# A change to a kernel

A Trainium2 kernel in raw Bass. Each change is traced through the code before it is run; then its result is given, and at the end why.

## The inputs

The reference program's inputs, by name, type and shape:

~~~text
L0_attn_x: float32 [4, 1024, 256]
L0_attn_Wqkvg: float32 [1024, 256]
L0_attn_bqkvg: float32 [1024]
L0_attn_wave_frequency: float32 [16]
L0_attn_wave_damping: float32 [16]
L0_attn_wave_phase: float32 [16]
L0_attn_field_coupling: float32 [16, 16]
L0_attn_Wout: float32 [256, 256]
L0_attn_bout: float32 [256]
L0_ffn_w_gate: float32 [704, 256]
L0_ffn_w_up: float32 [704, 256]
L0_ffn_w_down: float32 [256, 704]
L1_attn_w_qkv: float32 [256, 768]
L1_attn_w_out: float32 [256, 256]
L1_attn_b_out: float32 [256]
L1_ffn_Wr: float32 [256, 8]
L1_ffn_Wg: float32 [8, 256, 512]
L1_ffn_Wu: float32 [8, 256, 512]
L1_ffn_Wd: float32 [8, 512, 256]
L1_ffn_Sg: float32 [256, 512]
L1_ffn_Su: float32 [256, 512]
L1_ffn_Sd: float32 [512, 256]
~~~

## The kernel

This version passes the check below. Parts that the changes do not touch are left out, as marked.

~~~python
import concourse.bass as bass
from concourse import mybir
from contextlib import ExitStack
F32 = mybir.dt.float32
F32R = mybir.dt.float32r
BF16, F16 = mybir.dt.bfloat16, mybir.dt.float16
U32, U16 = mybir.dt.uint32, mybir.dt.uint16
ALU = mybir.AluOpType
ACT = mybir.ActivationFunctionType
AX = mybir.AxisListType
P = 128
B, N, D = 4, 1024, 256
# ... lines 13 to 16 left out
NCH = T // 512
# ... lines 18 to 41 left out
GROUPS = ((DIRECT, 8),) + tuple((i, min(i + 4, NE)) for i in range(8, NE, 4))
# ... lines 43 to 45 left out
AHEAD = 2
# ... lines 47 to 56 left out
XB, HB = 2 * D // BLK, 2 * FF // BLK
# ... lines 58 to 60 left out
def live(u, first, end):
    return not isinstance(u, int) or first <= u < end
def halves(c, h):
    return c // 2 * 3 + h if isinstance(c, int) else (c - h) + (c - h) // 2 + h
def build(nc, cst, xT, x, wqkvgT, wave_cols, bias_cols, coupling_rows, woutT, bout, wgu_rows, wd_rows, wqk_T, wo_rows, bo, wr, experts, out):
    ctx = ExitStack()
    with ctx:
# ... lines 68 to 193 left out
        inner = [nc.alloc_sbuf_tensor_at(f"inner{c}", [P, 4, CH], F32, offset=base + place["at"] - 8 * 1024 * (3 - c)) for c in range(AHEAD)]
# ... lines 195 to 322 left out
        def _(act):
# ... lines 324 to 371 left out
            for i, (table, turns) in enumerate(TABLES):
# ... lines 373 to 390 left out
            def normalise(b):
                act.wait_ge(rs_done, b + 1)
                for i in range(TB):
                    last_ = act.activation(X[:, b * TB + i], X[:, b * TB + i], ACT.Identity, scale=rstd[:, i:i + 1], bias=nmr[:, i:i + 1])
                last_.then_inc(ln_done, 1)
            for b in range(1, B):
                batch(b, (b - 1) % 2)
                if b > 1:
                    normalise(b - 2)
            wave(B - 1, (B - 1) % 2)
            normalise(B - 2)
# ... lines 402 to 419 left out
            normalise(B - 1)
# ... lines 421 to 433 left out
            def normalise(v, par):
                act.wait_ge(b_rs, v + 1)
                for i in range(2):
                    last_ = act.activation(X[:, 2 * v + i], X[:, 2 * v + i], ACT.Identity, scale=brs[:, par, i:i + 1], bias=bnm[:, par, i:i + 1])
                last_.then_inc(b_ln, 1)
            def step(u, par):
                if live(u, 3, NP + 3):
                    h_high(2 * u - 5, 1)
                if live(u, 4, NP + 4):
                    normalise(u - 4, par)
# ... lines 444 to 506 left out
            normalise(NP - 4, 0)
            h_size(NP - 1, 1)
            h_high(NT - 4, 0)
            fold_high()
            h_high(NT - 3, 1)
            normalise(NP - 3, 1)
            h_high(NT - 2, 0)
            y_high(0, 0)
            h_high(NT - 1, 1)
            x_high(1, 1)
            normalise(NP - 2, 0)
            act.preload_act_table(ACT.Exp)
            z_high(0, 0)
            normalise(NP - 1, 1)
            def rows_copied(c):
                act.wait_ge(d_rt, c + 1)
                wait(act, d_xlo, c - RX + 1)
                bank = c % 2 * 4
                act.activation(rx[:, c % RX], PS[:, bank:bank + 2], ACT.Copy).then_inc(d_rx, 1)
            def step_chunk(c, h):
                if live(c, 0, NCH):
                    exponentials(c, 0)
                if live(c, -2, NCH - 2):
                    x_high(c + 2, h)
                if live(c, 0, NCH):
                    exponentials(c, 1)
                if live(c, -1, NCH - 1):
                    y_high(c + 1, 1 - h)
                if live(c, 0, NCH):
                    p_high(c)
                if live(c, -1, NCH - 1):
                    z_high(c + 1, 1 - h)
                if isinstance(c, int) and c == NCH - 1:
                    rows_copied(0)
                    rows_copied(1)
                if isinstance(c, int) and c == NCH:
                    for n in range(2, 5):
                        rows_copied(n)
                if live(c, 1, NCH + 1):
                    normalise_chunk(c - 1, 1 - h)
            for c in range(2):
                step_chunk(c, c % 2)
            act.wait_ge(d_raw, 32)
            act.activation(hi_of[2], raw_of[2][:], ACT.Copy).then_inc(d_shi, 1)
            with act.Fori(1, B - 1) as b:
                for h in range(2):
                    step_chunk(2 * b + h, h)
            act.activation(SWh[:], shared_raw[:], ACT.Copy).then_inc(d_shi, 1)
            for c in range(NCH - 2, NCH + 1):
                step_chunk(c, c % 2)
            def x_high(n, h, rows):
                act.activation(DTh[:, h], rows, ACT.Copy).then_inc(d_xhi, 1)
            def x_high_late(n):
                act.wait_ge(d_lx, 16 * (n - AHEAD + 1))
                x_high(n, n % 2, late_rows[:])
            def load_rows(n):
                act.dma_start(late_rows[:], XTD[n]).then_inc(d_lx, 16)
            for n in range(AHEAD):
                x_high(n, n, rx[:, n])
            for c in range(5, NCH - 1):
                rows_copied(c)
            act.wait_ge(d_raw, 48)
            act.activation(hi_of[0], raw_of[0][:], ACT.Copy).then_inc(d_shi, 1)
            rows_copied(NCH - 1)
            act.wait_ge(d_max, 1)
            act.activation(sco[:], sco[:], ACT.Exp).then_inc(d_exp, 1)
            act.preload_act_table(ACT.Silu)
            act.wait_ge(xt_kept, 16 * (NCH - AHEAD))
            for n in range(4 * AHEAD):
                act.wait_ge(d_gu, n + 1)
                wait(act, d_hb, n - 1)
                act.activation(gs[:, n % 2], PS[:, 2 + 2 * (n % 2)], ACT.Silu).then_inc(d_si, 1)
            def normalise(c, first, end):
                act.wait_ge(d_rs, c + 1)
                for i in range(first, end):
                    last_ = act.activation(X[:, 4 * c + i], X[:, 4 * c + i], ACT.Identity, scale=rstd4[:, c, i:i + 1], bias=nmr4[:, c, i:i + 1])
                if end == 4 or c == NCH - 1:
                    last_.then_inc(d_ln, 1)
            def shared(c, chunks=((), (), (), ())):
                for j in range(4):
                    n = 4 * c + j
# ... lines 588 to 599 stand in the diff
                if c < NCH - 1:
                    x_high_late(c + 1)
            def x_high_e(i, h):
                act.wait_ge(e_t, i + 1)
                wait(act, e_gu, i - 1)
                act.activation(xeh[:, h].rearrange("p a c -> p (a c)"), PS[:, h, 0:D], ACT.Copy).then_inc(e_xhi, 1)
            def silu_e(i, h):
                act.wait_ge(e_gu, i + 1)
                wait(act, e_hb, i - 1)
                act.activation(gs[:, h], PS[:, 2], ACT.Silu).then_inc(e_si, 1)
            def h_high_e(i, h):
                act.wait_ge(e_ht, i + 1)
                wait(act, e_dn, i - 1)
                act.activation(heh[:, h].rearrange("p a c -> p (a c)"), PS[:, 4 + h], ACT.Copy).then_inc(e_hhi, 1)
            def rows(i, h):
                act.dma_start(xe[:, h], XS[bass.ds(i * P, P)]).then_inc(d_xe[h], 16)
            def tile(i, h, groups=None, first=False, final=False):
                if not first:
                    h_high_e(i - 1, 1 - h)
                silu_e(i, h)
                if not final:
                    x_high_e(i + 1, 1 - h)
                    if not isinstance(i, int) or DIRECT <= i + 3 < NE:
                        if groups is not None:
                            act.wait_ge(d_rows, 16 * groups)
                        rows(i + 3, 1 - h)
            x_high_e(0, 0)
            tile(0, 0, first=True)
            for i in range(1, 5):
                tile(i, i % 2, groups=1 if i == 3 else None)
            with act.Fori(0, NE // 4 - 2) as g:
                for i in range(5, 9):
                    tile(4 * g + i, i % 2, groups=g + 2 if i == 5 else None)
            act.wait_ge(d_rows, 16 * len(GROUPS))
            load_rows(AHEAD)
            for i in range(4 * (NE // 4) - 3, NE):
                tile(i, i % 2, final=i == NE - 1)
# ... lines 637 to 648 stand in the diff
            pool.memset(zrow[:], 0.0)
            def split_low(b, h):
                pool.wait_ge(x_hi, 2 * b + h + 1)
                pool.tensor_tensor(xl[:, h], xraw[:, h], xh[:, h].bitcast(F32), ALU.subtract).then_inc(x_lo, 1)
            split_low(0, 0)
            split_low(0, 1)
            pool.wait_ge(ld_c, 16)
            pool.wait_ge(dve_s, 2)
            pool.tensor_tensor(cpe[:], cpe[:], cs[:, 2].unsqueeze(2).to_broadcast([P, KD, HEADS]), ALU.mult)
            pool.drain()
            for m in range(KD):
                pool.tensor_tensor(QG[:, m, 1, CH:CH + D].rearrange("p (j d) -> p j d", d=HD),
                                   cpe[:, m].unsqueeze(2).to_broadcast([P, HEADS, HD]),
                                   C[:, C_CHAN:C_CHAN + HD].unsqueeze(1).to_broadcast([P, HEADS, HD]),
                                   ALU.mult).then_inc(mix_set, 1)
            def inverse_deviation(b):
                pool.wait_ge(mv_done, b + 1)
                wait(pool, ln_done, b)
                pool.tensor_tensor(rstd[:], mv[:, :, 1], C[:, C_EPS:C_EPS + TB], ALU.add)
                pool.tensor_tensor(nmr[:], zrow[:, 0:TB], mv[:, :, 0], ALU.subtract)
                pool.drain()
                pool.tensor_tensor(rstd[:], rstd[:], C[:, C_HALF:C_HALF + TB], ALU.pow)
                pool.drain()
                pool.tensor_tensor(nmr[:], nmr[:], rstd[:], ALU.mult).then_inc(rs_done, 1)
            split_low(1, 0)
            for m in range(KD):
                pool.wait_ge(act_s, 14 + m)
                pool.tensor_tensor(Wv[:, 0, m, 0:CH], Wv[:, 0, m, 0:CH], cosB[:, m], ALU.mult).then_inc(kernel_set, 1)
            split_low(1, 1)
            with pool.Fori(1, B - 1) as b:
                for h in range(2):
                    split_low(b + 1, h)
                inverse_deviation(b - 1)
            inverse_deviation(B - 2)
            def dequantise(dst, x_, s_, n, done):
                pool.tensor_tensor(dst.rearrange("p (b e) -> p b e", e=BLK), x_.rearrange("p (b e) -> p b e", e=BLK),
                                   s_.unsqueeze(2).to_broadcast([P, n // BLK, BLK]), ALU.mult).then_inc(done, 1)
            def x_grid(u, par):
                pool.wait_ge(xq_a, u + 1)
                wait(pool, xt, u)
                dequantise(bq[:], bx[:, par], qsc[:, par, 0:XB], 2 * D, xq_b)
            def dequantise_weights(g):
                pool.wait_ge(q_grid, g + 1)
                dequantise(wrow[:, g], wq1[g % 2][:], wsc[:, g % 2], 2 * FFP, wq_b)
            dequantise_weights(0)
            dequantise_weights(1)
            x_grid(0, 0)
            inverse_deviation(B - 1)
            pool.wait_ge(ln_done, B)
            pool.memset(hq[:, :, :, FF:], 0.0)
            def h_grid(v, par):
                pool.wait_ge(q_grid, v + 4)
                wait(pool, ht, 2 * v - 2)
                for i in range(2):
                    half = slice(i * FF, (i + 1) * FF)
                    dequantise(hq[:, par, i, 0:FF], hx[:, par, half],
                               qsc[:, 1 - par, XB + i * FF // BLK:XB + (i + 1) * FF // BLK], FF, hq_b)
            def deviation(v, par):
                pool.wait_ge(b_mv, v + 1)
                wait(pool, b_ln, v - 1)
                pool.tensor_tensor(brs[:, par], bmv[:, par, :, 1], C[:, C_EPS:C_EPS + 2], ALU.add)
                pool.tensor_tensor(bnm[:, par], zrow[:, 0:2], bmv[:, par, :, 0], ALU.subtract)
                pool.drain()
                pool.tensor_tensor(brs[:, par], brs[:, par], C[:, C_HALF:C_HALF + 2], ALU.pow)
                pool.drain()
                pool.tensor_tensor(bnm[:, par], bnm[:, par], brs[:, par], ALU.mult).then_inc(b_rs, 1)
            def step(u, par):
                if live(u, -1, NP - 2):
                    x_grid(u + 2, par)
                if live(u, 3, NP + 3):
                    deviation(u - 3, 1 - par)
                if live(u, 1, NP + 1):
                    h_grid(u - 1, 1 - par)
            step(-1, 1)
            dequantise_weights(2)
            for u in range(4):
                step(u, u % 2)
            with pool.Fori(2, NP // 2 - 1) as r:
                step(2 * r, 0)
                step(2 * r + 1, 1)
# ... lines 729 to 768 left out
                pool.tensor_tensor(lo, raw, hi.bitcast(F32), ALU.subtract).then_inc(w_ready, 1)
            def split_part(e, n):
                place_, half, cols = (e + 2) % SLOTS, n % 2, slice(n // 2 * 2 * D, (n // 2 + 1) * 2 * D)
                hi, lo, raw = (t[:, cols].rearrange("p (n d) -> p n d", d=D) for t in (hi_of[place_], lo_of[place_], raw_of[place_]))
                if half == 0:
                    pool.tensor_tensor(hi, raw, zrow[:, :].unsqueeze(1).to_broadcast([P, 2, D]), ALU.add).then_inc(high_part, 1)
                else:
                    pool.wait_ge(high_part, PARTS // 2 * (e - 2) + n // 2 + 1)
                    last_ = pool.tensor_tensor(lo, raw, hi.bitcast(F32), ALU.subtract)
                    if n == PARTS - 1:
                        last_.then_inc(w_ready, 1)
            def fetch(out_, i, done):
                pool.indirect_dma_start(out=out_, out_offset=None, in_=XD,
                                        in_offset=bass.IndirectOffsetOnAxis(ap=token_of[:, i:i + 1], axis=0)).then_inc(done, 16)
            def keep(g):
                first, end = GROUPS[g]
                pool.wait_ge(d_stage[g % 2], 16 * sum(GROUPS[n][1] - GROUPS[n][0] for n in range(g % 2, g + 1, 2)))
                wait(pool, d_rows, 16 * g)
                pool.dma_start(XS[first * P:end * P].rearrange("(n p) d -> p n d", p=P), stages[g % STAGES][:, 0:end - first]).then_inc(d_rows, 16)
            def gather_tokens(first, end, split=None, part=0, every_=2):
                for g in range(first, end):
                    if g >= STAGES:
                        pool.wait_ge(d_rows, 16 * (g - STAGES + 1))
                    for n, i in enumerate(range(*GROUPS[g])):
                        fetch(stages[g % STAGES][:, n], i, d_stage[g % 2])
                        if split is not None and n % every_ == every_ - 1:
                            split_part(split, part)
                            part += 1
                    if g > 0:
                        keep(g - 1)
            def load_expert(e):
                if e >= SLOTS:
                    used = pool.value_load(cum_tiles[0:1, e - SLOTS:e - SLOTS + 1], min_val=1, max_val=NE)
                    pool.wait_ge(e_dn, used)
                    pool.tensor_tensor(freed[:], zrow[:, 0:4], zrow[:, 0:4], ALU.add)
                pool.dma_start(raw_of[(e + 2) % SLOTS][:], experts[e]).then_inc(d_raw2, 16)
            def loaded(e):
                pool.wait_ge(d_raw2, 16 * (e - 1))
                split_expert(e)
            pool.wait_ge(x_kept, 16 * NCH)
            pool.wait_ge(d_token_of, 1)
            for i in range(DIRECT):
                if i >= 2:
                    pool.wait_ge((d_row0, d_row1)[i % 2], 16 * (i // 2))
                fetch(xe[:, i] if i < 2 else xd[:, i - 2], i, (d_row0, d_row1)[i % 2])
            load_expert(2)
            gather_tokens(0, 2)
            pool.wait_ge(d_dn, 2 * AHEAD)
            pool.wait_ge(d_raw2, 16)
            gather_tokens(2, 8, split=2)
            gather_tokens(8, 9)
            load_expert(3)
            gather_tokens(9, 10)
            pool.wait_ge(d_raw2, 16 * 2)
            gather_tokens(10, 12, split=3, every_=1)
            gather_tokens(12, 14, split=3, part=8)
            gather_tokens(14, len(GROUPS))
            load_expert(4)
            keep(len(GROUPS) - 1)
            loaded(4)
            for e in range(5, E):
                load_expert(e)
                loaded(e)
            def gather(c):
                for t in range(4):
                    for j in range(2):
                        pool.indirect_dma_start(out=gathered[c][:, j, t], out_offset=None, in_=YS,
                                                in_offset=bass.IndirectOffsetOnAxis(ap=pos[:, j, 4 * c + t:4 * c + t + 1], axis=0)
                                                ).then_inc(d_gr[c], 16)
                        pool.tensor_tensor(pause[:, 4 * c + t, j], zrow[:, 0:28], zrow[:, 0:28], ALU.add)
            def deviation4(n, first, end):
                pool.wait_ge(d_mv, end)
                chunks = slice(first, end)
                eps, half = (C[:, at:at + 4].unsqueeze(1).to_broadcast([P, end - first, 4]) for at in (C_EPS, C_HALF))
                zeros = zrow[:, 0:4].unsqueeze(1).to_broadcast([P, end - first, 4])
                pool.tensor_tensor(rstd4[:, chunks], mv4[:, chunks, :, 1], eps, ALU.add)
                pool.tensor_tensor(nmr4[:, chunks], zeros, mv4[:, chunks, :, 0], ALU.subtract).then_inc(p_dev, 1)
                pool.wait_ge(p_dev, 2 * n + 1)
                pool.tensor_tensor(rstd4[:, chunks], rstd4[:, chunks], half, ALU.pow).then_inc(p_dev, 1)
                pool.wait_ge(p_dev, 2 * n + 2)
# ... lines 849 to 860 stand in the diff
            dve.tensor_reduce(cs[:, 0], cpl[:], AX.X, ALU.max, negate=True).then_inc(dve_s, 1)
            dve.wait_ge(ld_wc, 32)
            dve.tensor_scalar(sm[:, 6], wc[:, 0], 0.15915494309189535, None, ALU.mult)
            dve.tensor_scalar(sm[:, 7], wc[:, 2], 0.15915494309189535, None, ALU.mult)
            dve.tensor_scalar(nbc[:], bc[:, 6:8], 0.5, None, ALU.mult)
            dve.memset(sm[:, 14], 0.25)
            dve.memset(sm[:, 15], 0.0)
            dve.drain()
            dve.tensor_scalar(sm[:, 4].bitcast(U32), sm[:, 6].bitcast(U32), 0xFFFFF000, None, ALU.bitwise_and)
            dve.tensor_scalar(sm[:, 13], sm[:, 7], ROUND, ROUND, ALU.add, ALU.subtract)
            dve.drain()
            dve.tensor_tensor(sm[:, 5], sm[:, 6], sm[:, 4], ALU.subtract)
            dve.tensor_tensor(sm[:, 17], sm[:, 7], sm[:, 13], ALU.subtract)
            dve.drain()
            dve.tensor_scalar(sm[:, 16], sm[:, 17], 0.25, None, ALU.add)
            dve.drain()
            for i in range(4):
                dve.tensor_scalar(sm[:, PHASE[i]], sm[:, 14 + i], TWO_PI, None, ALU.mult)
            for k in range(KD):
                dve.wait_ge(wq_hi, k + 1)
                dve.tensor_tensor(WQl[:, k], wraw[:, k], WQh[:, k].bitcast(F32), ALU.subtract).then_inc(wq_lo, 1)
            dve.wait_ge(act_s, 2)
            dve.reciprocal(cs[:, 2], cs[:, 1]).then_inc(dve_s, 1)
            dve.wait_ge(ld_c, 16)
            iota = C[:, C_IOTA:C_IOTA + CH]
            for m in range(KD):
                dve.tensor_scalar(F1[:, m], iota, sm[:, 4, m:m + 1], None, ALU.mult)
                dve.tensor_scalar(F2[:, m], iota, sm[:, 5, m:m + 1], None, ALU.mult)
            dve.drain()
            dve.tensor_scalar(S1[:], F1[:], ROUND, ROUND, ALU.add, ALU.subtract)
            dve.tensor_scalar(S2[:], F2[:], ROUND, ROUND, ALU.add, ALU.subtract)
            dve.drain()
            dve.tensor_tensor(F1[:], F1[:], S1[:], ALU.subtract)
            dve.tensor_tensor(F2[:], F2[:], S2[:], ALU.subtract)
            dve.drain()
            dve.tensor_tensor(Wv[:, 0, :, 0:CH], F1[:], F2[:], ALU.add)
            dve.drain()
            for i, (table, turns) in enumerate(TABLES):
                for m in range(KD):
                    dve.tensor_scalar(turns[:, m], Wv[:, 0, m, 0:CH], sm[:, 14 + i, m:m + 1], ROUND, ALU.add, ALU.add)
                dve.drain()
                dve.scalar_tensor_tensor(turns[:, 0:KD], turns[:, 0:KD], ROUND, Wv[:, 0, :, 0:CH], ALU.subtract, ALU.subtract).then_inc(turns_done, 1)
            dve.wait_ge(ld_wo, 32)
            dve.tensor_copy(onr[:], C[0:2, C_ONE:C_ONE + P])
            dve.tensor_copy(obr[:, 1], ob[:])
            dve.drain()
            dve.tensor_tensor(obr[:, 0], ob[:], obr[:, 1].bitcast(F32), ALU.subtract)
            dve.drain()
            dve.tensor_copy(obr[0:1, 0], ob[0:1, :]).then_inc(ob_rows, 1)
            def queries(c):
                for m in range(KD):
                    dve.wait_ge(act_q, KD * c + m + 1)
                    dve.scalar_tensor_tensor(qf[:, m], eq[:, m], 1.0, rq[:, m], ALU.min, ALU.add).then_inc(dve_a, 1)
            def keys(c):
                for m in range(KD):
                    dve.wait_ge(act_k, KD * c + m + 1)
                    dve.scalar_tensor_tensor(kf[:, m], ek[:, m], 1.0, rk[:, m], ALU.min, ALU.add).then_inc(dve_a, 1)
            def half(b, par, h):
                c = 2 * b + h
                tok = slice(h * CH, (h + 1) * CH)
                if h == 0:
                    queries(c)
                    keys(c)
                else:
                    keys(c)
                    queries(c)
                dve.drain()
                for m in range(KD):
                    dve.wait_ge(act_g, KD * c + m + 1)
                    dve.scalar_tensor_tensor(QG[:, m, par, tok], eg[:, m], 1.0, qf[:, m], ALU.add, ALU.mult).then_inc(dve_a, 1)
                for m in range(KD):
                    dve.wait_ge(proj, 8 * c + ORDER[h].index(6 + m) + 1)
                    if h == 0:
                        dve.scalar_tensor_tensor(DEP[:, m], PS[:, 6 + m], bc[:, 4 + m:5 + m], kf[:, m],
                                                 ALU.add, ALU.mult).then_inc(dve_v, 1)
                    else:
                        dve.scalar_tensor_tensor(kf[:, m], PS[:, 6 + m], bc[:, 4 + m:5 + m], kf[:, m],
                                                 ALU.add, ALU.mult, accum_out=dsum[:, m, 0:1]).then_inc(dve_v, 1)
                dve.drain()
            half(0, 0, 0)
# ... lines 941 to 1104 left out
            def step(u, par):
# ... lines 1106 to 1111 left out
                if has_x or has_h:
                    part = slice(0 if has_x else XB, XB + HB if has_h else XB)
                    scales(qsc[:, par, part], qinv[:, part])
# ... lines 1115 to 1256 left out
            for n in range(AHEAD):
# ... lines 1258 to 1278 left out
            for j, (oh, top) in enumerate(((oh1, rt[2]), (oh2, rt[3]))):
# ... lines 1280 to 1289 left out
                if j == 0:
                    dve.scalar_tensor_tensor(sco[:], oh[:], -2.0, sco[:], ALU.mult, ALU.add)
                    dve.wait_ge(xt_kept, 16 * (NCH - AHEAD))
# ... lines 1293 to 1325 left out
                              C[:, C_IOTA:C_IOTA + NE + 1].unsqueeze(2).to_broadcast([P, NE + 1, E]), ALU.is_le)
            hidden(1, 0)
            dve.drain()
            dve.tensor_scalar(r8[3][:], r8[3][:], float(P), None, ALU.mult)
            dve.tensor_reduce(past[:], bigt[:], AX.X, ALU.add)
            dve.drain()
            dve.tensor_tensor(slot[:], slot[:], every(r8[3][:]), ALU.add)
            dve.drain()
            for j, oh in enumerate((oh1, oh2)):
                dve.tensor_tensor(tmp[:], slot[:], oh[:], ALU.mult)
                dve.drain()
                dve.tensor_reduce(posf[:, :, j], tmp[:], AX.X, ALU.add)
                dve.drain()
            dve.tensor_copy(pos[:], posf[:].rearrange("p t j -> p j t"))
            dve.tensor_scalar(tilef[:], posf[:], 1.0 / P, 0.5 / P - 0.5, ALU.mult, ALU.add)
            hidden(1, 1)
            dve.drain()
            dve.tensor_scalar(tile_of[:].rearrange("p t j d -> p (t j) d"), twice(tilef[:]), ROUND, ROUND, ALU.add, ALU.subtract)
            dve.drain()
            dve.scalar_tensor_tensor(row_of[:].rearrange("p t j d -> p (t j) d"), tile_of[:].rearrange("p t j d -> p (t j) d"), -float(P),
                                     twice(posf[:]), ALU.mult, ALU.add)
            each_tile = in_tile[:].rearrange("p t j (n d) -> p (t j) n d", d=2)
            dve.tensor_tensor(each_tile, pairs(columns[:, 0:NE + 1], 2 * NT), doubled(tile_of[:], (NE + 1) // 2), ALU.is_equal)
            hidden(1, 2)
            dve.drain()
            dve.tensor_tensor(each_tile, each_tile, doubled(tokens[:].rearrange("p t (j d) -> p t j d", d=2), (NE + 1) // 2),
                              ALU.mult).then_inc(d_tile, 1)
            def added(c):
                for w in range(2):
                    dve.wait_ge(d_dn, 2 * c + w + 1)
                    rows = X[:, 4 * c + 2 * w:4 * c + 2 * w + 2]
                    src = PS[:, (4 if c == 1 else 6) + w].rearrange("p (t d) -> p t d", d=D)
                    dve.tensor_tensor(rows, src, rows, ALU.add).then_inc(d_add, 1)
            dve.wait_ge(x_kept, 16 * NCH)
            for q in range(4):
                dve.tensor_tensor(in_row[:, 8 * q:8 * q + 8].rearrange("p t j (n d) -> p (t j) n d", d=2), pairs(columns[:], 16),
                                  doubled(row_of[:, 8 * q:8 * q + 8], P // 2), ALU.is_equal).then_inc(d_row, 1)
                if q == 0:
                    hidden(1, 3)
            dve.tensor_scalar(past[:], past[:], float(E - 1), None, ALU.min)
            dve.drain()
            dve.tensor_scalar(third[:], past[:], 1.0 / SLOTS, 1.0 / SLOTS, ALU.mult, ALU.add)
            dve.drain()
            dve.tensor_scalar(third[:], third[:], ROUND, ROUND, ALU.add, ALU.subtract)
            dve.drain()
            dve.tensor_scalar(past[:], past[:], float(E + 1), 2.0 * E, ALU.mult, ALU.add)
            dve.drain()
            dve.scalar_tensor_tensor(of_tile[:], third[:], -float(SLOTS * E), past[:], ALU.mult, ALU.add)
            dve.wait_ge(d_table, 1)
            dve.tensor_scalar(token_of[:], PS[:, 0, 0:NE], float(TOKEN_0), None, ALU.add).then_inc(d_token_of, 1)
            added(0)
            def gated(c, part):
                if part == 0:
                    dve.wait_ge(d_gr[c], 16 * 8)
                dve.drain()
                for t in range(2 * (part % 2), 2 * (part % 2) + 2):
                    at = 4 * c + t
                    dve.scalar_tensor_tensor(X[:, at], gathered[c][:, part // 2, t], gate[:, part // 2, at:at + 1], X[:, at], ALU.mult, ALU.add)
            def statistics(c):
                h = c % 2 * 4
                dve.drain()
                for i in range(4):
                    dve.bn_stats(st6[:, h + i], X[:, 4 * c + i])
                dve.drain()
                for i in range(4):
                    last_ = dve.bn_aggr(mv4[:, c, i], st6[:, h + i])
                last_.then_inc(d_mv, 1)
            def shared(c, parts=((), (), (), ()), done=()):
                for j in range(4):
                    n = 4 * c + j
                    dve.wait_ge(d_si, n + 1)
                    wait(dve, d_hhi, n - 1 - 4 * AHEAD)
                    dve.tensor_tensor(hb[:, j % 2], PS[:, 3 + 2 * (j % 2)], gs[:, j % 2], ALU.mult).then_inc(d_hb, 1)
                    for piece in parts[j][:1]:
                        gated(*piece)
                    dve.wait_ge(d_hhi, n + 1 - 4 * AHEAD)
                    dve.tensor_tensor(Hl[:, j], hb[:, j % 2], Hh[:, j].bitcast(F32), ALU.subtract).then_inc(d_hlo, 1)
                    for piece in parts[j][1:]:
                        gated(*piece)
                if c < NCH - 1:
# ... lines 1406 to 1411 stand in the diff
                dve.tensor_tensor(xel[:, h].rearrange("p a c -> p (a c)"), PS[:, h, 0:D],
                                  xeh[:, h].rearrange("p a c -> p (a c)").bitcast(F32), ALU.subtract).then_inc(e_xlo, 1)
            def hidden_e(i, h):
                dve.wait_ge(e_si, i + 1)
                wait(dve, e_ht, i - 1)
                dve.tensor_tensor(hb[:, h], PS[:, 3], gs[:, h], ALU.mult).then_inc(e_hb, 1)
            def h_low_e(i, h):
                dve.wait_ge(e_hhi, i + 1)
                dve.tensor_tensor(hel[:, h].rearrange("p a c -> p (a c)"), PS[:, 4 + h],
                                  heh[:, h].rearrange("p a c -> p (a c)").bitcast(F32), ALU.subtract).then_inc(e_hlo, 1)
            def y_out(i, h):
                dve.wait_ge(e_dn, i + 1)
                if not isinstance(i, int) or i >= 2:
                    dve.wait_ge(e_st[h], 8 * (i - h))
                dve.tensor_copy(ye[:, h], PS[:, 6 + h, 0:D]).then_inc(e_y, 1)
            def tile(i, h, first=False, final=False):
                if not first:
                    h_low_e(i - 1, 1 - h)
                hidden_e(i, h)
                if not final:
                    x_low_e(i + 1, 1 - h)
                if not first:
                    y_out(i - 1, 1 - h)
            x_low_e(0, 0)
            added(1)
            tile(0, 0, first=True)
            tile(1, 1)
            tile(2, 0)
            with dve.Fori(1, (NE - 5) // 2) as r:
                tile(2 * r + 1, 1)
                tile(2 * r + 2, 0)
            for i in range(NE - 4, NE):
                tile(i, i % 2, final=i == NE - 1)
                if i == NE - 3:
                    x_low_late(AHEAD)
            h_low_e(NE - 1, 0)
            y_out(NE - 1, 0)
            dve.wait_ge(d_rows, 16 * len(GROUPS))
            shared(2)
# ... lines 1451 to 1458 stand in the diff
                at = 4 * (NCH - 1) + i
                last_ = dve.tensor_scalar(X[:, at], X[:, at], rstd4[:, NCH - 1, i:i + 1], nmr4[:, NCH - 1, i:i + 1], ALU.mult, ALU.add)
            last_.then_inc(d_last, 1)
        @block.tensor
        def _(pe):
            def three(out_, wh, wl, vh, vl, first, last_):
                pe.matmul(out_, wh, vh, start=first, stop=False)
                pe.matmul(out_, wh, vl, start=False, stop=False)
                return pe.matmul(out_, wl, vh, start=False, stop=last_)
            def project(b, h):
                c = 2 * b + h
                pe.wait_ge(x_lo, c + 1)
                for j in ORDER[h]:
                    o = COLUMN[j]
                    if j < 6:
                        wait(pe, (act_q, act_g, act_k)[j // 2], KD * (c - 1) + j % 2 + 1)
                    else:
                        wait(pe, dve_v, KD * (c - 1) + j - 5)
                    if h == 1 and j < 2:
                        wait(pe, wave0, KD * (b - 1) + j + 1)
                    if h == 0 and 2 <= j < 6:
                        wait(pe, ln_sum, TB // 2 * (b - 1))
                    for k in range(KD):
                        mm = three(PS[:, j], WQh[:, k, o * P:(o + 1) * P], WQl[:, k, o * P:(o + 1) * P],
                                   xh[:, h, k], xl[:, h, k], k == 0, k == KD - 1)
                    mm.then_inc(proj, 1)
            def couple(b, c):
                pe.wait_ge(mix_scaled, KD)
                pe.wait_ge(y_sum, b + 1)
                for m in range(KD):
                    pe.wait_ge(act_q, KD * c + m + 1)
                    for k in range(KD):
                        mm = pe.matmul(PS[:, m], MC[:, k, m * P:(m + 1) * P], Y[:, k], start=k == 0, stop=k == KD - 1)
                    mm.then_inc(coup, 1)
            def out_project(b, c):
                pe.wait_ge(ob_rows, 1)
                pe.wait_ge(act_g, KD * (c + 1))
                pe.wait_ge(act_k, KD * (c + 1))
                for i in range(TB // 2):
                    pe.matmul(PS[:, 2 + i].rearrange("p (t d) -> p t d", d=D), onr[:], obr[:, 0].unsqueeze(1).to_broadcast([2, 2, D]),
                              start=True, stop=False)
                pe.wait_ge(w_tail, KD * (b + 1))
                for i in range(TB):
                    for k in range(KD):
                        mm = pe.matmul(PS[:, 2 + i // 2, (i % 2) * D:(i % 2 + 1) * D], Wv[:, b % 2, k, i * P:(i + 1) * P], woraw[:, k],
                                       start=False, stop=k == KD - 1 and i % 2 == 1)
                    mm.then_inc(oproj, 1)
            pe.wait_ge(wq_lo, KD)
            project(0, 0)
            pe.wait_ge(ld_c, 16)
            pe.wait_ge(mix_set, KD)
            for k in range(KD):
                pe.wait_ge(act_q, k + 1)
                for m in range(KD):
                    t = pe.transpose(PS[:, k, m * P:(m + 1) * P], QG[:, m, 1, CH + k * P:CH + (k + 1) * P], ident)
                t.then_inc(pe_s, 1)
            pe.wait_ge(act_s, 5)
            project(0, 1)
            for b in range(1, B):
                project(b, 0)
                couple(b - 1, 2 * b)
                project(b, 1)
                out_project(b - 1, 2 * b + 1)
            couple(B - 1, 2 * B - 1)
            pe.wait_ge(ln_sum, TB // 2 * (B - 1))
            out_project(B - 1, 2 * B - 1)
            def weights_transpose(g):
                pe.wait_ge(wq_b, g // 2 + 1)
                if g < 4:
                    wait(pe, wt_lo, g - 1)
                else:
                    pe.wait_ge(wt_lo, 4)
                    pe.wait_ge(wt_hi, g)
                for j in range(6):
                    if g < 4:
                        src = wrow[:, g // 2, j * D + (g % 2) * P:j * D + (g % 2 + 1) * P]
                    else:
                        i = 3 * (g - 4) + j // 2
                        src = wrow[:, 2, (j % 2) * FFP + i * P:(j % 2) * FFP + (i + 1) * P]
                    t = pe.transpose(weights[g][2][:, j * P:(j + 1) * P], src, ident)
# ... lines 1539 to 1759 left out
            def down_s(c):
                wait(pe, d_add, 2 * c)
                for j in range(4):
                    n = 4 * c + j
                    pe.wait_ge(d_hlo, n + 1 - 4 * AHEAD)
# ... lines 1765 to 1804 left out
            def tile(i, h, before=None, first=False, final=False):
                place = place_of(i)
                expert, at = place % E, place // E * SLOT
                if not first:
# ... lines 1809 to 1816 left out
                if not first:
# ... lines 1818 to 1834 left out
            at = tile(0, 0, first=True)
            pe.wait_ge(d_add, 2 * AHEAD)
# ... lines 1837 to 1849 left out
            for c in range(AHEAD, NCH):
# ... lines 1851 to 1915 left out
~~~

## The check

Each version is built for the chip and then run in the instruction-level simulator with its race detector on. The run must end, and the outputs must be finite and agree with the reference within bounds. A version can fail by a data race, a semaphore race, a deadlock, NaN or inf, wrong values, a read of memory that it has not written, or a refusal by the build. The simulator fills memory that was never written with NaN and refuses most reads of bytes that still belong to an earlier tile.

## Change 1, to the kernel above

~~~diff
--- before.py
+++ after.py
@@ -588,12 +588,12 @@
                     act.wait_ge(d_gu, n + 1)
                     act.wait_ge(d_hb, n - 1)
                     act.activation(gs[:, j % 2], PS[:, 2 + 2 * (j % 2)], ACT.Silu).then_inc(d_si, 1)
-                    for piece in chunks[j]:
-                        normalise(*piece)
                     act.wait_ge(d_hb, n + 1)
                     if j == 0:
                         act.wait_ge(d_dn, 2 * c)
                     act.activation(Hh[:, j], hb[:, j % 2], ACT.Copy).then_inc(d_hhi, 1)
+                    for piece in chunks[j]:
+                        normalise(*piece)
                     if j == 1 and c < NCH - 1:
                         act.wait_ge(d_xlo, c + 1)
                         load_rows(c + 1)
@@ -637,12 +637,12 @@
                 if i == NE - 3:
                     x_high_late(AHEAD)
             h_high_e(NE - 1, 0)
-            for c in range(AHEAD, NCH - 2):
+            for c in range(AHEAD, 5):
                 shared(c)
-            shared(NCH - 2, chunks=((), (), ((0, 0, 2),), ((0, 2, 4),)))
-            shared(NCH - 1, chunks=(((1, 0, 2),), ((1, 2, 4),), ((2, 0, 2),), ((2, 2, 4),)))
-            for c in range(3, NCH - 1):
-                normalise(c, 0, 4)
+            shared(5, chunks=((), (), (), ((0, 0, 4),)))
+            shared(6, chunks=(((1, 0, 4),), (), (), ((2, 0, 4),)))
+            shared(7, chunks=((), ((3, 0, 4),), ((4, 0, 4),), ((5, 0, 4),)))
+            normalise(6, 0, 4)
             normalise(NCH - 1, 0, 2)
         @block.gpsimd
         def _(pool):
@@ -849,12 +849,16 @@
                 pool.tensor_tensor(nmr4[:, chunks], nmr4[:, chunks], rstd4[:, chunks], ALU.mult).then_inc(d_rs, end - first)
             pool.wait_ge(e_st0, 16 * ((NE + 1) // 2))
             pool.wait_ge(e_st1, 16 * (NE // 2))
-            for c in range(NCH - 1):
+            for c in range(5):
                 gather(c)
             deviation4(0, 0, 2)
-            gather(NCH - 1)
-            for n, (first, end) in enumerate(((2, 5), (5, 6), (6, 7), (7, 8))):
-                deviation4(n + 1, first, end)
+            gather(5)
+            deviation4(1, 2, 3)
+            gather(6)
+            deviation4(2, 3, 6)
+            gather(7)
+            deviation4(3, 6, 7)
+            deviation4(4, 7, 8)
         @block.vector
         def _(dve):
             dve.wait_ge(ld_cp, 16)
@@ -1406,6 +1410,10 @@
                     x_low_late(c + 1)
                 for d in done:
                     statistics(d)
+                if c == NCH - 1:
+                    for part in range(4):
+                        gated(c, part)
+                    dve.drain()
                 added(c)
             def x_low_e(i, h):
                 dve.wait_ge(e_xhi, i + 1)
@@ -1451,8 +1459,8 @@
             shared(3, (((0, 0),), ((0, 1),), ((0, 2),), ((0, 3), (1, 0))), (0,))
             shared(4, (((1, 1),), ((1, 2), (1, 3)), ((2, 0),), ((2, 1), (2, 2))), (1,))
             shared(5, (((2, 3),), ((3, 0), (3, 1)), ((3, 2),), ((3, 3), (4, 0))), (2,))
-            shared(6, (((4, 1), (4, 2)), ((4, 3),), ((5, 0), (5, 1)), ((5, 2), (5, 3))), (3, 4))
-            shared(7, (((6, 0),), ((6, 1), (6, 2)), ((6, 3), (7, 0)), ((7, 1), (7, 2), (7, 3))), (5, 6))
+            shared(6, (((4, 1), (4, 2)), ((4, 3),), ((5, 0), (5, 1)), ((5, 2), (5, 3))), (3, 4, 5))
+            shared(7, (((6, 0),), ((6, 1), (6, 2)), ((6, 3),), ()), (6,))
             statistics(NCH - 1)
             dve.wait_ge(d_rs, NCH)
             for i in range(2, 4):
~~~

### Trace

1. Diff by place.
 - ACT `shared`: the `normalise(*piece)` loop moves from before `act.wait_ge(d_hb, n + 1)` to after the `Hh[:, j]` copy. It touches X, rstd4, nmr4, d_rs, d_ln.
 - ACT tail: the pieces are re-dealt over shared(5), shared(6) and shared(7), then `normalise(6, 0, 4)`. Touches d_rs and d_ln.
 - Pool: gathers 5, 6 and 7 now sit between the `deviation4` calls, and the groups become (0,2), (2,3), (3,6), (6,7), (7,8). Touches gathered, d_gr, d_mv, p_dev, d_rs.
 - DVE `shared`: for c = 7, `gated(7, 0..3)` and a drain are added before `added(7)`. Touches X[:, 28:32].
 - DVE calls: statistics(5) moves into shared(6). The gated(7) pieces leave the j loop of shared(7). Touches st6, mv4, d_mv.

2. ACT piece format. `chunks[j]` must be a tuple of triples. In shared(5), chunks[3] = ((0, 0, 4),), which gives normalise(0, 0, 4). In shared(6), chunks[0] is ((1,0,4),) and chunks[3] is ((2,0,4),). In shared(7), j = 1, 2, 3 hold chunks 3, 4, 5. Chunk 6 follows, then `normalise(NCH - 1, 0, 2)`. All of 0 to 6 get tiles 0..3 once, and chunk 7 gets tiles 0 and 1. DVE does tiles 2 and 3 with its `range(2, 4)` tail. No tile is missed or done twice.

3. d_ln count. The increment comes `if end == 4 or c == NCH - 1`. Old: chunk 0 incremented only on its second half, so there was one per chunk. New: one each for 0..6 plus one for chunk 7, 8 in all, in ascending chunk order. Whoever waits for c + 1 sees the same meaning.

4. Pool counts. `deviation4` waits `d_mv` >= end and adds end - first to d_rs. That gives d_rs = 2, 3, 6, 7, 8. The n arguments are 0..4, so p_dev waits are (1,2), (3,4), (5,6), (7,8), (9,10), each reached only by the call's own two increments. The final 8 meets DVE's `dve.wait_ge(d_rs, NCH)`. Shapes: (3,6) gives [P,3,4] broadcasts and (2,3) gives [P,1,4]; both are plain slices of rstd4, mv4 and C.

5. DVE d_mv order. The printed `done` tuples give: shared(3) statistics(0), d_mv 1; shared(4) gives 2; shared(5) gives 3; shared(6) runs 3, 4, 5 and gives 4, 5, 6; shared(7) gives 7; the tail gives 8. The order is 0..7, so d_mv >= end means that chunks below end are complete.

6. Is each chunk's X complete when statistics reads it? Chunk 5: `added(5)` runs at the end of shared(5). Its gated parts are (5,0), (5,1) at j = 2 and (5,2), (5,3) at j = 3 of shared(6). statistics(5) follows and begins with `dve.drain()`. Chunk 6: added(6) ends shared(6); parts (6,0), (6,1), (6,2), (6,3) lie in j = 0, 1, 1, 2 of shared(7); statistics(6) follows. Chunk 7: gated(7, 0..3), drain, added(7), then statistics(7). All four parts are present, since part // 2 picks the expert and part % 2 the pair of tiles.

7. Same-engine hazards on X[:, 28:32]. Part 2 rewrites the tiles of part 0, but each `gated` call opens with a drain. The last part and `added(7)` have the new `dve.drain()` between them. added(7) and statistics(7) have the drain at the start of `statistics`. The Trainium skill warns that the pipeline flush between DVE ops does not make a read-after-write safe; here explicit drain instructions stand at each such pair, the form the surrounding passing code relies on. Adding gated terms before the shared term changes only fp32 order.

8. st6 reuse. statistics(3) and statistics(5) both use h = 4, statistics(4) uses h = 0. Between the bn_aggr reads of 3 and the bn_stats writes of 5 stand several drains. mv4[:, c] is separate per chunk. Closed.

9. Deadlock question, gather side. gated(5,0) in shared(6) needs d_gr[5] >= 128. gather(5) follows deviation4(0,0,2), which needs d_mv 2 from the end of shared(4): earlier in DVE order. gated(6,0) in shared(7) j = 0 needs gather(6), which follows deviation4(1,2,3), needing d_mv 3 from the end of shared(5). gated(7,0) at the end of shared(7) needs gather(7), behind deviation4(2,3,6), needing d_mv 6 from the end of shared(6). Each precedes its waiter. Leaving gated(7) inside the loop would also have been satisfiable; the move only gives slack.

10. Deadlock question, ACT side. normalise(0) at shared(5) j = 3 needs d_rs 1: d_mv 2, end of DVE shared(4), whose h_high and x_high for that point ACT has already issued. normalise(1) needs d_rs 2, the same source. normalise(2) at shared(6) j = 3 needs d_rs 3, hence d_mv 3 at the end of DVE shared(5). That point needs `x_low_late(6)`, fed by ACT's `x_high_late(6)` at the end of ACT shared(5): earlier. normalise(3) at shared(7) j = 1 needs d_rs 4, hence d_mv 6 from the end of DVE shared(6), which needs ACT's d_hhi for n = 27 and x_high_late(7), both issued before shared(7).

11. ACT tail. normalise(4) and (5) need 5 and 6, given by the same deviation4(2,3,6). normalise(6) needs d_rs 7: d_mv 7 and gather(7), neither of which needs more than d_hhi of n = 31 from ACT, already issued. normalise(7,0,2) needs d_rs 8, after gated(7), `added(7)` and statistics(7). `added(7)` needs d_dn from PE, which needs Hh and Hl of shared(7), issued before the tail. No cycle.

12. PE side. `down_s` has `wait(pe, d_add, 2 * c)`; for c = 7 it needs 14, from added(6) at the end of shared(6). Delaying added(7) holds nothing that it waits for itself. Part of `down_s` is left out, but its printed wait is met.

13. Moved normalise and other ACT data. The Hh copy keeps its own waits on d_hb, and for j = 0 on d_dn. `load_rows(c + 1)` keeps `d_xlo` before it. normalise writes X of a chunk only after d_rs >= c + 1, which follows d_mv, which follows the last DVE writer of that chunk. rstd4 is covered by p_dev before the final increment.

14. Could a gathered buffer be overwritten early? Their allocation is left out. Gathers 5 and 6 used to start with no d_mv wait, gather 7 after d_mv 2. Now they start after 2, 3 and 6, so every write of these three gathers is later than before and orderings from earlier tenants are kept or strengthened. Its readers still wait for the full 128, which the Trainium skill requires as the sign that all data has landed; eight DMAs share one semaphore but only the total is awaited.

15. Weighing. Counts, piece lists, drains and wait chains all close. The riskiest new access is the read-modify-write of X[:, 28:32] by gated(7) right before `added(7)`, closed by the new `dve.drain()`. The next is gather(7) behind d_mv 6, closed by statistics(5) being in shared(6). The forecast is a pass, with a little doubt for the left-out allocations and output stores.

Verdict before the run: it passes the check (chance of passing: 92 in 100).

### Result

The version passed the check. It also gave the right result on a Trainium2 chip.

## Why change 1 passed

A near version failed with a data race:

~~~text
RaceCondition: Single-core race (core 0)
READ(X_49) without proper synchronization with prior op WRITE(X_49) which is DVE instruction #1318, but this READ is only synchronized with DVE instructions through #1317.
Prior Instruction I-4434 : DVE TensorScalarPtr out=[dt.float32@X_49_set+7680:[[8192, 128], [1, 256]]] in=[dt.float32@gathered7_213_set+1536:[[2048, 128], [1, 256]], dt.float32@gate_149_set+62:[[64, 128], [1, 1]], dt.float32@X_49_set+7680:[[8192, 128], [1, 256]]] op0=AluOpType.mult reverse0=False op1=AluOpType.add reverse1=False apply_transpose=False is_tensor_scalar_addr=False is_scalar_tensor_tensor=True is_tensor_tensor_scan=False negate_second_output=False 
[cut]
~~~

From that version to this one:

~~~diff
--- before.py
+++ after.py
@@ -1414,4 +1414,5 @@
                     for part in range(4):
                         gated(c, part)
+                    dve.drain()
                 added(c)
             def x_low_e(i, h):
~~~

The easiest place to break was X tiles 28 to 31 in the last DVE `shared` call. `gated(c, part)` for part 3 writes tiles 30 and 31, and `added(c)` then reads and rewrites `X[:, 4 * c + 2 * w:4 * c + 2 * w + 2]`, tiles 30 and 31 at w = 1. `gated` drains only before its own writes, and `added` waits only on `d_dn`, which PE raises. The added `dve.drain()` is what orders the pair.

The near version lacks exactly that line. Its message names a write at `X_49_set+7680`, and 7680 / 256 = 30. The `gate` offset 62 is 32 + 30, and the `gathered7` offset 1536 is 1024 + 512, so the writer is part 3, t = 2. The reader is not printed; likely it is the w = 1 add. It is ordered only through #1317, one instruction short.

Before the change the (7, 3) piece was also issued before `added(7)`, but `statistics(5)` and `statistics(6)` stood between, each with drains. Now `statistics(6)` runs ahead of the gated loop, so that cover is gone. The rule is from the message, which demands synchronisation between a DVE write and a later DVE read. The Trainium skill's vector page agrees that the automatic flush does not make same-engine read-after-write safe.

The trace in hindsight. The forecast was right. Step 7 decided it: it placed the new `dve.drain()` between the last gated part and `added(7)`, and step 15 named that pair as the riskiest, which is the pair the near version's message points to. The last sentence of step 7 is off, since all four `gated(7, ...)` pieces already came before `added(7)` in the old code, so not even the fp32 order changes. Steps 9 to 11 left the wait chains without a cycle, and the finished run bears that out. The doubts in steps 12 and 14 rested on left-out lines, part of `down_s` and the allocation of `gathered`; the pass settles them for the simulator, and the chip run gave the right result too.

To carry over. When DVE work is moved next to another DVE instruction on the same tiles, check which drains used to lie between them, inside helpers such as `statistics` too, and that an explicit one, or a wait that covers the write, now separates the last write from the first read.
